# Reordered prologue steps for sequences 0 and 1, and V weights and bias staged through ytok with ScalarE copies

A Trainium2 kernel in raw Bass, reviewed for correctness before it was run.

## The reference

~~~python
import numpy as np
import jax
import jax.numpy as jnp
def _softmax(x, axis=-1):
    return jax.nn.softmax(x, axis=axis)
def _gelu(x):
    return jax.nn.gelu(x, approximate=True)
def _silu(x):
    return jax.nn.silu(x)
def _sigmoid(x):
    return jax.nn.sigmoid(x)
def _layernorm(x, axis=-1, eps=1e-05):
    m = jnp.mean(x, axis=axis, keepdims=True)
    v = jnp.var(x, axis=axis, keepdims=True)
    return (x - m) / jnp.sqrt(v + eps)
def _scatter_add(tgt, idx, src, axis=0):
    return tgt.at[idx].add(src)
def _segment_sum(src, seg, n):
    return jax.ops.segment_sum(src, seg, n)
kernel_name = 'mk_seq_postln_d1_jaxref_r4_7eecaf'
def setup_inputs(seed: int=0):
    np.random.seed(seed)
    _w = jnp.asarray
    def _L0_attn_setup():
        import jax, jax.numpy as jnp
        import numpy as np
        D_MODEL = 256
        N_HEADS = 16
        HEAD_DIM = D_MODEL // N_HEADS
        WINDOW = 128
        LOCAL_BLOCK = 64
        LATENT_TOKENS = 64
        LATENT_D = 64
        LATENT_HEADS = 4
        LATENT_HD = LATENT_D // LATENT_HEADS
        NEG = -1000000000.0
        def _local_attention(q, k, v):
            B, H, S, hd = q.shape
            bs = min(S, max(WINDOW, LOCAL_BLOCK))
            nb = S // bs
            w = WINDOW
            L = bs + w - 1
            k_pad = jnp.pad(k, ((0, 0), (0, 0), (w - 1, 0), (0, 0)))
            v_pad = jnp.pad(v, ((0, 0), (0, 0), (w - 1, 0), (0, 0)))
            starts = jnp.arange(nb) * bs
            idx = starts[:, None] + jnp.arange(L)[None, :]
            kb = k_pad[:, :, idx]
            vb = v_pad[:, :, idx]
            qb = q.reshape(B, H, nb, bs, hd)
            q_pos = starts[:, None] + jnp.arange(bs)[None, :]
            k_gpos = starts[:, None] + jnp.arange(L)[None, :] - (w - 1)
            dist = q_pos[:, :, None] - k_gpos[:, None, :]
            allowed = (dist > 0) & (dist <= w) & (k_gpos[:, None, :] >= 0)
            scale = 1.0 / np.sqrt(hd)
            scores = jnp.einsum('bhnqd,bhnkd->bhnqk', qb, kb) * scale
            scores = jnp.where(allowed, scores, NEG)
            attn = jax.nn.softmax(scores, axis=-1)
            attn = jnp.where(allowed.any(-1)[None, None, :, :, None], attn, 0.0)
            out = jnp.einsum('bhnqk,bhnkd->bhnqd', attn, vb)
            return out.reshape(B, H, S, hd)
        key = jax.random.key(seed)
        ks = jax.random.split(key, 14)
        B, S = (2, 1024)
        s = 0.02
        f32 = jnp.float32
        return {'x': jax.random.normal(ks[0], (B, S, D_MODEL), f32), 'qkv_w': jax.random.normal(ks[1], (D_MODEL, 3 * D_MODEL), f32) * s, 'qkv_b': jnp.zeros((3 * D_MODEL,), f32), 'rq_w': jax.random.normal(ks[2], (D_MODEL, LATENT_D), f32) * s, 'rq_b': jnp.zeros((LATENT_D,), f32), 'rkv_w': jax.random.normal(ks[3], (D_MODEL, 2 * LATENT_D), f32) * s, 'rkv_b': jnp.zeros((2 * LATENT_D,), f32), 'rout_w': jax.random.normal(ks[4], (LATENT_D, D_MODEL), f32) * s, 'rout_b': jnp.zeros((D_MODEL,), f32), 'out_w': jax.random.normal(ks[5], (D_MODEL, D_MODEL), f32) * s, 'out_b': jnp.zeros((D_MODEL,), f32), 'gl_w': jax.random.normal(ks[6], (HEAD_DIM, 1), f32) * s, 'gr_w': jax.random.normal(ks[7], (HEAD_DIM, 1), f32) * s}
    _L0_attn_in = _L0_attn_setup()
    def _L0_ffn_setup():
        import jax, jax.numpy as jnp
        import numpy as np
        EPS = 1e-08
        def _ternary_linear(x, w):
            alpha = jnp.mean(jnp.abs(w))
            w_t = jnp.sign(w) * (jnp.abs(w) > 0.5 * alpha).astype(w.dtype)
            w_q = w + jax.lax.stop_gradient(w_t - w)
            d = x.shape[-1]
            rms = jnp.sqrt(jnp.sum(x * x, axis=-1, keepdims=True)) / jnp.sqrt(jnp.asarray(d, x.dtype))
            x_norm = x / (rms + EPS)
            return jnp.einsum('bsd,fd->bsf', x_norm, w_q)
        key = jax.random.key(seed)
        k1, k2, k3 = jax.random.split(key, 3)
        d_model, d_ff = (256, 1024)
        B, S = (4, 1024)
        x = jax.random.normal(k1, (B, S, d_model), dtype=jnp.float32)
        w_up = jax.random.normal(k2, (d_ff, d_model), dtype=jnp.float32) * 0.02
        w_down = jax.random.normal(k3, (d_model, d_ff), dtype=jnp.float32) * 0.02
        return {'x': x, 'w_up': w_up, 'w_down': w_down}
    _L0_ffn_in = _L0_ffn_setup()
    _d = {'L0_attn_x': _L0_attn_in['x'], 'L0_attn_qkv_w': _L0_attn_in['qkv_w'], 'L0_attn_qkv_b': _L0_attn_in['qkv_b'], 'L0_attn_rq_w': _L0_attn_in['rq_w'], 'L0_attn_rq_b': _L0_attn_in['rq_b'], 'L0_attn_rkv_w': _L0_attn_in['rkv_w'], 'L0_attn_rkv_b': _L0_attn_in['rkv_b'], 'L0_attn_rout_w': _L0_attn_in['rout_w'], 'L0_attn_rout_b': _L0_attn_in['rout_b'], 'L0_attn_out_w': _L0_attn_in['out_w'], 'L0_attn_out_b': _L0_attn_in['out_b'], 'L0_attn_gl_w': _L0_attn_in['gl_w'], 'L0_attn_gr_w': _L0_attn_in['gr_w'], 'L0_ffn_w_up': _L0_ffn_in['w_up'], 'L0_ffn_w_down': _L0_ffn_in['w_down']}
    _x0 = _d['L0_attn_x']
    _d['L0_attn_x'] = jax.random.normal(jax.random.fold_in(jax.random.key(seed), 1), (16, 512, 256), dtype=_x0.dtype)
    del _x0
    return _d
def reference(L0_attn_x, L0_attn_qkv_w, L0_attn_qkv_b, L0_attn_rq_w, L0_attn_rq_b, L0_attn_rkv_w, L0_attn_rkv_b, L0_attn_rout_w, L0_attn_rout_b, L0_attn_out_w, L0_attn_out_b, L0_attn_gl_w, L0_attn_gr_w, L0_ffn_w_up, L0_ffn_w_down):
    def _L0_attn_ref(x, qkv_w, qkv_b, rq_w, rq_b, rkv_w, rkv_b, rout_w, rout_b, out_w, out_b, gl_w, gr_w):
        import jax, jax.numpy as jnp
        import numpy as np
        D_MODEL = 256
        N_HEADS = 16
        HEAD_DIM = D_MODEL // N_HEADS
        WINDOW = 128
        LOCAL_BLOCK = 64
        LATENT_TOKENS = 64
        LATENT_D = 64
        LATENT_HEADS = 4
        LATENT_HD = LATENT_D // LATENT_HEADS
        NEG = -1000000000.0
        def _local_attention(q, k, v):
            B, H, S, hd = q.shape
            bs = min(S, max(WINDOW, LOCAL_BLOCK))
            nb = S // bs
            w = WINDOW
            L = bs + w - 1
            k_pad = jnp.pad(k, ((0, 0), (0, 0), (w - 1, 0), (0, 0)))
            v_pad = jnp.pad(v, ((0, 0), (0, 0), (w - 1, 0), (0, 0)))
            starts = jnp.arange(nb) * bs
            idx = starts[:, None] + jnp.arange(L)[None, :]
            kb = k_pad[:, :, idx]
            vb = v_pad[:, :, idx]
            qb = q.reshape(B, H, nb, bs, hd)
            q_pos = starts[:, None] + jnp.arange(bs)[None, :]
            k_gpos = starts[:, None] + jnp.arange(L)[None, :] - (w - 1)
            dist = q_pos[:, :, None] - k_gpos[:, None, :]
            allowed = (dist > 0) & (dist <= w) & (k_gpos[:, None, :] >= 0)
            scale = 1.0 / np.sqrt(hd)
            scores = jnp.einsum('bhnqd,bhnkd->bhnqk', qb, kb) * scale
            scores = jnp.where(allowed, scores, NEG)
            attn = jax.nn.softmax(scores, axis=-1)
            attn = jnp.where(allowed.any(-1)[None, None, :, :, None], attn, 0.0)
            out = jnp.einsum('bhnqk,bhnkd->bhnqd', attn, vb)
            return out.reshape(B, H, S, hd)
        B, S, D = x.shape
        qkv = x @ qkv_w + qkv_b
        q, k, v = jnp.split(qkv, 3, axis=-1)
        def heads(t):
            return t.reshape(B, S, N_HEADS, HEAD_DIM).transpose(0, 2, 1, 3)
        local = _local_attention(heads(q), heads(k), heads(v))
        chunk = -(-S // min(LATENT_TOKENS, S))
        nlat = S // chunk
        pooled = x.reshape(B, nlat, chunk, D).mean(axis=2)
        chunk_ids = jnp.arange(S) // chunk
        rq = (x @ rq_w + rq_b).reshape(B, S, LATENT_HEADS, LATENT_HD).transpose(0, 2, 1, 3)
        rkv = pooled @ rkv_w + rkv_b
        rk, rv = jnp.split(rkv, 2, axis=-1)
        rk = rk.reshape(B, nlat, LATENT_HEADS, LATENT_HD).transpose(0, 2, 1, 3)
        rv = rv.reshape(B, nlat, LATENT_HEADS, LATENT_HD).transpose(0, 2, 1, 3)
        lscale = 1.0 / np.sqrt(LATENT_HD)
        lscores = jnp.einsum('bhsd,bhld->bhsl', rq, rk) * lscale
        lat_allowed = jnp.arange(nlat)[None, :] < chunk_ids[:, None]
        lscores = jnp.where(lat_allowed[None, None], lscores, NEG)
        lattn = jax.nn.softmax(lscores, axis=-1)
        lattn = jnp.where(lat_allowed.any(-1)[None, None, :, None], lattn, 0.0)
        lat_out = jnp.einsum('bhsl,bhld->bhsd', lattn, rv)
        lat_out = lat_out.transpose(0, 2, 1, 3).reshape(B, S, LATENT_D)
        remote = lat_out @ rout_w + rout_b
        remote_h = remote.reshape(B, S, N_HEADS, HEAD_DIM).transpose(0, 2, 1, 3)
        gate = jax.nn.sigmoid(local @ gl_w + remote_h @ gr_w)
        mixed = gate * local + (1.0 - gate) * remote_h
        mixed = mixed.transpose(0, 2, 1, 3).reshape(B, S, D)
        return mixed @ out_w + out_b
    def _L0_ffn_ref(x, w_up, w_down):
        import jax, jax.numpy as jnp
        import numpy as np
        EPS = 1e-08
        def _ternary_linear(x, w):
            alpha = jnp.mean(jnp.abs(w))
            w_t = jnp.sign(w) * (jnp.abs(w) > 0.5 * alpha).astype(w.dtype)
            w_q = w + jax.lax.stop_gradient(w_t - w)
            d = x.shape[-1]
            rms = jnp.sqrt(jnp.sum(x * x, axis=-1, keepdims=True)) / jnp.sqrt(jnp.asarray(d, x.dtype))
            x_norm = x / (rms + EPS)
            return jnp.einsum('bsd,fd->bsf', x_norm, w_q)
        h = jax.nn.gelu(_ternary_linear(x, w_up), approximate=False)
        return _ternary_linear(h, w_down)
    x = L0_attn_x
    x = _layernorm(x + _L0_attn_ref(x, L0_attn_qkv_w, L0_attn_qkv_b, L0_attn_rq_w, L0_attn_rq_b, L0_attn_rkv_w, L0_attn_rkv_b, L0_attn_rout_w, L0_attn_rout_b, L0_attn_out_w, L0_attn_out_b, L0_attn_gl_w, L0_attn_gr_w), axis=-1)
    x = _layernorm(x + _L0_ffn_ref(x, L0_ffn_w_up, L0_ffn_w_down), axis=-1)
    return x
_drawn_inputs = setup_inputs
def setup_inputs(seed=0):
    import zlib
    import numpy as np
    out = dict(_drawn_inputs(seed))
    spreads = {'L0_attn_qkv_b': (0.0, 0.504),
     'L0_attn_rq_b': (0.0, 0.8),
     'L0_attn_rkv_b': (0.0, 0.8),
     'L0_attn_rout_b': (0.0, 0.532),
     'L0_attn_out_b': (0.0, 0.1)}
    factors = {'L0_attn_qkv_w': 8.0,
     'L0_attn_rq_w': 8.0,
     'L0_attn_rkv_w': 8.0,
     'L0_attn_rout_w': 8.0,
     'L0_attn_gl_w': 8.0,
     'L0_attn_gr_w': 8.0}
    for name, (base, spread) in spreads.items():
        noise = np.random.default_rng([zlib.crc32(name.encode()), seed]).standard_normal(out[name].shape)
        drawn = base * np.exp(spread * noise) if base else spread * noise
        out[name] = jnp.asarray(drawn.astype(out[name].dtype))
    for name, factor in factors.items():
        out[name] = (out[name] * factor).astype(out[name].dtype)
    return out
~~~

## The kernel before

This version passed the check below.

Parts that the change does not touch are left out, as marked.

~~~python
from contextlib import ExitStack
import numpy as np
import concourse.bass as bass
from concourse import mybir
ALU = mybir.AluOpType
ACT = mybir.ActivationFunctionType
F32 = mybir.dt.float32
BF16 = mybir.dt.bfloat16
F16 = mybir.dt.float16
X = mybir.AxisListType.X
RADD = bass.bass_isa.ReduceOp.add
P = 128
NEG = -1.0e30
EPS = 1e-5
B, S, D = 16, 512, 256
H, HD = 16, 16
LH, LHD, LAT = 4, 16, 64
LD = LH * LHD
F = 1024
NB = S // P
KT = D // P
FT = F // P
CHUNK = S // LAT
SCALE = float(HD) ** -0.5
LSCALE = float(LHD) ** -0.5
VW = HD + 2
RW = D + H
PVW = 32
QPART = (0, 0, 0, 1, 1, 2)
KPART = (0, 1, 2, 0, 1, 0)
ROWS = HD * len(QPART)
STACKED = 16 * 2 * len(QPART)
EXC, PAD = ROWS, ROWS + 1
MAXR = ROWS + 2
KA, KB = ROWS + 2, ROWS + 4
GT = 32
NG = P // GT
BAND = GT + P
HG = H // 4
NU = HG * NB
NPT = 3
MH = 3
NM = -(-NB * H // MH)
A_STEPS = 16
A_OF = [[v for v in range(NM) if v * A_STEPS // NM == u] for u in range(A_STEPS + 2)]
T_AT = (9, A_STEPS)
T_AFTER = (-(-NB * H // 2 // MH) - 1, NM - 1)
NR = 3
TRAIL = 2
NP_VEC, NF_VEC = 5, 17
X_T, QK, LAT_IN, LAT_SCORES, LAT_EXP, VALUES, LAT_NORM, LAT_T, LAT_O, REMOTE = 0, 1, 5, 6, 7, 9, 13, 14, 16, 17
NSTEP_P = REMOTE + NB // 2
GATE, MIX_T, OUT, NORM, XN_T, XN_HI, XN_LO, UP = 0, 1, 2, 4, 6, 8, 9, 10
END = UP + FT
SECOND_HALF = (
    ("P", X_T), ("F", GATE), ("P", QK), ("P", QK + 1), ("P", QK + 2), ("P", QK + 3), ("F", MIX_T),
    ("P", LAT_IN), ("F", OUT), ("F", OUT + 1), ("P", LAT_SCORES), ("F", NORM), ("P", VALUES),
    ("F", NORM + 1), ("P", LAT_EXP), ("P", VALUES + 1), ("F", XN_T), ("F", XN_T + 1), ("F", XN_HI),
    ("P", LAT_EXP + 1), ("F", XN_LO), ("P", VALUES + 2), ("F", UP), ("F", UP + 1), ("P", VALUES + 3),
    ("P", LAT_NORM), ("F", UP + 2), ("P", LAT_T), ("F", UP + 3), ("P", LAT_T + 1), ("F", UP + 4),
    ("P", LAT_O), ("F", UP + 5), ("P", REMOTE), ("F", UP + 6), ("P", REMOTE + 1), ("F", UP + 7), ("F", END))
STEPS_P = [k for phase, k in SECOND_HALF if phase == "P"]
assert sorted(STEPS_P) == list(range(NSTEP_P))
assert [k for phase, k in SECOND_HALF if phase == "F"] == list(range(END + 1))
STAT_AT = 3
FIRST_HALF = NU + 2
R_RQ, R_RKV, R_LS, R_V, R_LT, R_LO, R_REM = 6, 7, 8, 10, 14, 16, 17
P_RESULTS = {k: [] for k in range(NSTEP_P)} | {X_T: [0, 1], LAT_IN: [R_RKV, R_RQ], LAT_O: [R_LO]}
P_RESULTS |= {QK + c: [2 + c] for c in range(4)} | {LAT_SCORES: [R_LS, R_LS + 1]}
P_RESULTS |= {VALUES + b: [R_V + b] for b in range(NB)} | {LAT_T + t: [R_LT + t] for t in range(2)}
P_RESULTS |= {REMOTE + i: [R_REM + i, R_REM + i + NB // 2] for i in range(NB // 2)}
F_RESULTS = {GATE: [("O", HG - 1)], OUT: [("F", 2)], OUT + 1: [("F", 3)], END: [("F", 14)]}
F_RESULTS |= {UP + f: [("F", 6 + f)] for f in range(FT)}
PREP, SUMS, TERNARY, UP_T, DOWN_T = range(5)
def order_of_attention(i):
    order = [("S", i, 0)]
    for u in range(FIRST_HALF):
        if u + 1 < NU:
            order.append(("S", i, u + 1))
        following = [("A", i + 1, v) for v in A_OF[u] if v or i == 0] if i + 1 < B else []
        order += following[:1]
        if u >= 2:
            order.append(("PV", i, u - 2))
        order += following[1:]
        if u >= 7 and (u - 7) % NB == 0 and (u - 7) // NB < HG - 1:
            order.append(("O", i, (u - 7) // NB))
        order += [("T", i + 1, t) for t in range(2) if u == T_AT[t] and i + 1 < B]
    return order
def order_of_second_half(i):
    order = [(phase, i if phase == "F" else i + 2, k) for phase, k in SECOND_HALF if phase == "F" or i + 2 < B]
    return order + ([("A", i + 2, 0)] if i + 2 < B else []) + [("LAST", i, 0)]
def order_of_prologue():
    order = [("P", 0, k) for k in (X_T, QK, QK + 1, QK + 2, QK + 3, LAT_IN)] + [("W", 0, PREP)]
    order += [("P", 0, k) for k in (VALUES, VALUES + 1, VALUES + 2, VALUES + 3)] + [("W", 0, SUMS)]
    order += [("P", 1, k) for k in (X_T, QK, QK + 1, QK + 2, QK + 3)]
    between = [("P", 0, k) for k in (LAT_SCORES, LAT_EXP, LAT_EXP + 1, LAT_NORM, LAT_T, LAT_T + 1, LAT_O, REMOTE,
                                     REMOTE + 1)]
    between += [("P", 1, k) for k in (LAT_IN, VALUES, VALUES + 1, VALUES + 2, VALUES + 3)]
    order += between[:4]
    between = between[4:]
    for v in range(NM):
        order.append(("A", 0, v))
        if v % 2 == 1 and between:
            order.append(between.pop(0))
        order += [("T", 0, t) for t in range(2) if v == T_AFTER[t] + 1 or v == T_AFTER[t] == NM - 1]
    order += between + [("W", 0, TERNARY)]
    order += [("P", 1, k) for k in (LAT_SCORES, LAT_EXP, LAT_EXP + 1, LAT_NORM)] + [("W", 0, UP_T), ("W", 0, DOWN_T)]
    return order + [("P", 1, k) for k in (LAT_T, LAT_T + 1, LAT_O, REMOTE, REMOTE + 1)]
PROLOGUE = order_of_prologue()
def bank_uses():
    steps = list(PROLOGUE)
    for i in range(B):
        steps += order_of_attention(i) + order_of_second_half(i)
    work, work_used, p, p_used, p_done = {}, [0, 0], {}, [0] * 4, {}
    for phase, i, k in steps:
        for result in [(phase, k)] if phase in "ATO" else F_RESULTS.get(k, []) if phase == "F" else []:
            slot = sum(work_used) % 2
            work[(i,) + result] = slot, work_used[slot]
            work_used[slot] += 1
        for result in P_RESULTS[k] if phase == "P" else []:
            bank = sum(p_used) % 4
            p[i, result] = bank, p_used[bank]
            p_used[bank] += 1
            p_done[i] = list(p_used)
    return work, p, p_done
WORK_USE, P_USE, P_DONE = bank_uses()
# ... lines 127 to 152 left out
def build(nc, x, qkv_w, qkv_b, rq_w, rq_b, rkv_w, rkv_b, rout_w, rout_b, out_w, out_b, gl_w, gr_w,
          w_up, w_down, out):
    with ExitStack() as ctx:
        def sb(name, shape, dt=F32):
            return ctx.enter_context(nc.sbuf_tensor(name, shape, dt))
        def sem(name):
            return ctx.enter_context(nc.semaphore(name))
# ... lines 160 to 169 left out
        wqk = sb("wqk", [P, KT, 2 * D])
        wv = sb("wv", [P, KT, H, VW])
        wrq = sb("wrq", [P, KT, LD])
        wrk = sb("wrk", [P, KT, LD])
# ... lines 174 to 179 left out
        brv = sb("brv", [P, LD])
        bv = sb("bv", [P, H, VW])
        brem = sb("brem", [P, RW])
        bout = sb("bout", [P, D])
        glb = sb("glb", [P, HD])
        grb = sb("grb", [P, HD])
        wup_t = sb("wup_t", [P, KT, F], F16)
        wdn_t = sb("wdn_t", [P, FT, D], F16)
# ... lines 188 to 208 left out
        gate = sb("gate", [P, 5, NB, H])
        ytok = sb("ytok", [P, NB, D])
        stats = sb("stats", [P, NB, 6])
        mv = sb("mv", [P, NB, 2])
        rs = sb("rs", [P, 5, NB])
        nbias = sb("nbias", [P, NB])
        x1 = sb("x1", [P, NB, D])
        mixT = sb("mixT", [P, KT, S])
        xnT = sb("xnT", [P, 2, KT, S], F16)
        hbuf = sb("hbuf", [P, 2, S])
        tern_up = sb("tern_up", [P, 2, S])
        h_hi = sb("h_hi", [P, NR, S], F16)
        h_lo = sb("h_lo", [P, NR, S], F16)
        nat_all = sb("nat", [P, FT * D + KT * F])
        mixed = x1
        xn = mixT[:, :, :].rearrange("p t n -> p (t n)").rearrange("p (b d) -> p b d", b=NB)
        lat_p = Pt[:, 0, :, :].rearrange("p b (h l) -> p b h l", h=LH)
        qk_rest = Pt[:, 0:2, :, :].rearrange("p k a b -> p (k a b)").rearrange("p (t n) -> p t n", t=4)
        lat_pT = Pt[:, 2, :, :].rearrange("p b (t n) -> p b t n", t=2)
        h_sum = oT
        work = ctx.enter_context(nc.psum_tensor("work", [P, 2, 512], F32))
        scores = ctx.enter_context(nc.psum_tensor("scores", [P, 2, 2, 512], F32))
        oacc = ctx.enter_context(nc.psum_tensor("oacc", [P, 2, 512], F32))
        parts_dram = nc.dram_tensor("parts_scratch", [3, 2, P, 2 * S], BF16, kind="Internal").ap()
        nmax_dram = nc.dram_tensor("nmax_scratch", [2, H, S], BF16, kind="Internal").ap()
        passed = sem("passed")
        wqk_in = sem("wqk_in")
        bqk_in = sem("bqk_in")
        w_in = sem("w_in")
        ff_in = sem("ff_in")
        ones_set = sem("ones_set")
        wide_set = sem("wide_set")
        wqk_ready = sem("wqk_ready")
        consts = sem("consts")
        alpha_part = sem("alpha_part")
        alpha_all = sem("alpha_all")
        tern = sem("tern")
        tern_T = sem("tern_T")
        wt_done = sem("wt_done")
        prep_done = sem("prep_done")
        q_consts = sem("q_consts")
        stack_consts = sem("stack_consts")
        pool_chain = sem("pool_chain")
        vec_chain = sem("vec_chain")
        x_in = sem("x_in")
        xres_in = sem("xres_in")
        xres_done = sem("xres_done")
        w_full = [sem(f"w_full{k}") for k in range(2)]
        w_taken = [sem(f"w_taken{k}") for k in range(2)]
        p_full = [sem(f"p_full{k}") for k in range(4)]
        p_taken = [sem(f"p_taken{k}") for k in range(4)]
        p_vec = sem("p_vec")
        pooled_in = sem("pooled_in")
        rk_ready = sem("rk_ready")
# ... lines 263 to 308 left out
        START = Seq(0, 0, 0), Seq(1, 1, 0)
# ... lines 310 to 315 left out
        wqk_raw = xres[:, :, :].rearrange("p b d -> p (b d)").rearrange("p (t n) -> p t n", t=KT)
        def in_pairs(stack):
            flat = stack[:, :, :].rearrange("p h n -> p (h n)") if len(stack.shape) == 3 else stack[:, :]
            return flat.bitcast(F32)
        def in_blocks(rows):
            return rows.rearrange("p (b c) -> p b c", c=P)
        ONE_PAIR = float(np.array([0x3F803F80], np.uint32).view(np.float32)[0])
        def rows_of_all(v, n):
            return bass.AP(v.tensor, v.offset, [[0, P], [1, n]])
        loads = [
            (nat[0].rearrange("p (t d) -> p t d", t=FT), w_up.rearrange("(t p) d -> p t d", p=P)),
            (nat[1].rearrange("p (t f) -> p t f", t=KT), w_down.rearrange("(t p) f -> p t f", p=P)),
            (wqk_raw, qkv_w[:, 0:2 * D].rearrange("(t p) n -> p t n", p=P)),
            (wrq[:, :, :], rq_w.rearrange("(t p) n -> p t n", p=P)),
            (wrk[:, :, :], rkv_w[:, 0:LD].rearrange("(t p) n -> p t n", p=P)),
            (wrv[:, :, :], rkv_w[:, LD:2 * LD].rearrange("(t p) n -> p t n", p=P)),
            (wout[:, :, :], out_w.rearrange("(t p) n -> p t n", p=P)),
            (wro[0:LD, 0:D], rout_w),
            (wro[LD:2 * LD, 0:D], rout_w),
            (brq[0:LD, :], rq_b.rearrange("(p a) -> p a", a=1)),
            (brq[LD:2 * LD, :], rq_b.rearrange("(p a) -> p a", a=1)),
            (brk[0:LD, :], rkv_b[0:LD].rearrange("(p a) -> p a", a=1)),
            (brk[LD:2 * LD, :], rkv_b[0:LD].rearrange("(p a) -> p a", a=1)),
            (brv[:, :], rows_of_all(rkv_b[LD:2 * LD], LD)),
            (bv[:, :, 0:HD], bass.AP(qkv_b.tensor, qkv_b.offset + 2 * D, [[0, P], [HD, H], [1, HD]])),
            (brem[:, 0:D], rows_of_all(rout_b, D)),
            (bout[:, :], rows_of_all(out_b, D)),
            (glb[:, :], rows_of_all(gl_w, HD)),
            (grb[:, :], rows_of_all(gr_w, HD)),
        ] + [(wv[:, t, :, 0:HD], qkv_w[t * P:(t + 1) * P, 2 * D:3 * D].rearrange("p (h d) -> p h d", h=H))
             for t in range(KT)]
        ff_loads, wqk_load, loads = loads[:2], loads[2], loads[3:]
        bqk_loads = [(bqk[h:P:H // 2, :], qkv_b[0:2 * D].rearrange("(t h d) -> h d t", t=4, d=HD)[h])
                     for h in range(H // 2)]
        W_ALL, W_FF, W_BQK = 16 * len(loads), 16 * len(ff_loads), 16 * len(bqk_loads)
        def wait_alone(eng, semaphore, value):
            eng.wait_ge(semaphore, value)
            eng.sem_inc(passed, 1)
        @block.sync
        def _(sp):
            xs = x.rearrange("s (b p) d -> s p b d", p=P)
            outs = out.rearrange("s (b p) d -> s p b d", p=P)
            def of_seq(t, i):
                return t[i] if isinstance(i, int) else t[bass.ds(i, 1)].squeeze(0)
            def load_x(s):
                if not s.first:
                    wait_alone(sp, pooled_sums, count(s, 1, -1))
                sp.dma_start(xtok[:, :, :], of_seq(xs, s.i)).then_inc(x_in, 16)
            def load_xres(s):
                if s.first:
                    wait_alone(sp, wqk_ready, 4)
                else:
                    for t in range(2):
                        slot, k = work_use(s.before(), "F", 2 + t)
                        wait_alone(sp, w_taken[slot], k + 1)
                sp.dma_start(xres[:, :, :], of_seq(xs, s.i)).then_inc(xres_in, 16)
            def restack(s):
# ... lines 373 to 376 left out
                for k in range(2):
# ... lines 378 to 382 left out
                    for r in range(len(QPART)):
# ... lines 384 to 386 left out
                        sp.dma_start(stack, parts_dram[(QPART, KPART)[k][r], k].rearrange(
                            "(d h) n -> d (h n)", d=HD)).then_inc(stacks_in[s.par], 16)
            def move_max(s):
                for t in range(2):
# ... lines 391 to 397 left out
            def store_before(s):
                wait_alone(sp, y_ready, count(s, NB, -1))
                sp.dma_start(of_seq(outs, s.i - 1), ytok[:, :, :]).then_inc(y_out, 16)
            def body(s):
                later = s.second_next()
# ... lines 403 to 411 left out
            with nc.allow_non_contiguous_dma(reason="bias columns, a few hundred elements"):
                load_x(Seq(0, 0, 0))
                sp.dma_start(*wqk_load).then_inc(wqk_in, 16)
                for dst, src in loads:
                    sp.dma_start(dst, src).then_inc(w_in, 16)
            load_x(Seq(1, 1, 0))
            for dst, src in ff_loads:
# ... lines 419 to 429 left out
        def _(pool):
# ... lines 431 to 438 left out
            link(pool.tensor_copy(identb[:, :], ident[:, :]))
            pool.sem_inc(consts, 1)
            link(pool.memset(wv[:, :, :, HD:VW], 0.0))
            link(pool.memset(bv[:, :, HD:VW], 1.0))
            link(pool.memset(rv_bd[:, :, :], 0.0))
            link(pool.memset(diag_mask[:, :, :], 1.0))
# ... lines 445 to 458 left out
            link(pool.memset(power[:, :, :], 0.5))
            pool.sem_inc(consts, 1)
            link(pool.memset(in_pairs(Qs[0])[EXC:PAD + 1], 0.0))
            def rest_of_consts():
# ... lines 463 to 477 left out
                link(pool.memset(dead[0:1, 0, :], 1.0))
                pool.memset(live[0:CHUNK, 0, :], 0.0).then_inc(consts, 1)
            def exclude():
                k_rows, q_rows = Ks[0][EXC:PAD + 1, :], Qs[0][EXC:PAD + 1, :, :]
# ... lines 482 to 490 left out
            def p_step(s, k):
                if k in (QK, QK + 1, QK + 2, LAT_IN):
                    t = min(k - QK, 3)
                    if k == LAT_IN:
                        pool.wait_ge(rk_ready, count(s, 1, 0))
                        pool.tensor_tensor(lat_bd[:, :, :], rk_sb[:, :].unsqueeze(1).to_broadcast([P, LH, LAT]),
# ... lines 497 to 513 left out
            def f_step(s, k):
# ... lines 515 to 519 left out
                if k == XN_HI:
                    for b in range(NB):
                        pool.wait_ge(rstd_inv, count(s, 2, b // 2))
                        pool.tensor_scalar(x1[:, b, :], ytok[:, b, :], mv[:, b, 0:1], rs[:, 4, b:b + 1],
                                           ALU.subtract, ALU.mult).then_inc(x1_ready, 1)
                if UP <= k < END:
# ... lines 526 to 534 left out
            def w_step(j):
                if j == PREP:
                    pool.wait_ge(part2, 4)
                    exclude()
                    pool.wait_ge(q_consts, 1)
                    rest_of_consts()
                    pool.wait_ge(consts, 3)
                if j == SUMS:
                    link(pool.memset(Vp[:, :, :, H * VW:], 0.0))
                    pool.sem_inc(q_consts, 1)
# ... lines 545 to 574 left out
        def _(act):
            def p_step(s, k):
                if k == X_T:
                    for t in range(KT):
                        bank, n = p_use(s, t)
                        act.wait_ge(p_full[bank], n + 1)
                        if not s.first:
                            for b in range(NB):
                                last, m = p_use(s.before(), R_V + b)
                                act.wait_ge(p_full[last], m + 1)
                        nc.scalar.activation(xT[:, t, :], p_bank(bank), ACT.Copy).then_inc(p_taken[bank], 1)
                if QK <= k < QK + 4:
                    t = k - QK
                    bank, n = p_use(s, 2 + t)
                    act.wait_ge(p_full[bank], n + 1)
                    if t == 0 and not s.first:
                        act.wait_ge(parts_out, count(s, 2, -1) * 48)
                    nc.scalar.activation(parts[:, 0, t, :], p_bank(bank), ACT.Identity,
                                         bias=bqk[:, t:t + 1]).then_inc(part0, 1)
                if k == LAT_IN:
                    for t in range(4):
                        bank, n = p_use(s, 2 + t)
                        act.wait_ge(p_taken[bank], n + 1)
                        nc.scalar.activation(parts[:, 1, t, :], qk_rest[:, t, :], ACT.Copy).then_inc(part1, 1)
                        if t == 0:
                            bank, n = p_use(s, R_RKV)
                            act.wait_ge(pooled_sums, count(s, 1, 0))
                            nc.scalar.activation(pooled[:, :, :].rearrange("p t l -> p (t l)"),
                                                 p_bank(bank)[:, S // 2:S // 2 + KT * LAT], ACT.Copy
                                                 ).then_inc(pooled_in, 1)
                if LAT_EXP <= k < LAT_EXP + 2:
                    b2 = k - LAT_EXP
                    bank, n = p_use(s, R_LS + b2)
                    act.wait_ge(p_taken[bank], n + 1)
                    lp = lat_p[:, 2 * b2:2 * b2 + 2, :, :].rearrange("p b h l -> p (b h l)")
                    nc.scalar.activation(lp, lp, ACT.Exp, scale=LSCALE).then_inc(lat_exp, 1)
                if LAT_T <= k < LAT_T + 2:
                    t = k - LAT_T
                    bank, n = p_use(s, R_LT + t)
                    act.wait_ge(p_full[bank], n + 1)
                    nc.scalar.activation(lat_pT[:, 2 * t:2 * t + 2, :, :].rearrange("p b t n -> p (b t n)"),
                                         p_bank(bank), ACT.Copy).then_inc(p_taken[bank], 1)
                if k == LAT_O:
                    bank, n = p_use(s, R_LO)
                    act.wait_ge(p_full[bank], n + 1)
                    nc.scalar.activation(lat_oT[:, :], p_bank(bank)[:, 0:S // 2], ACT.Copy
                                         ).then_inc(p_taken[bank], 1)
            def max_high(s, t):
# ... lines 623 to 626 left out
                nc.scalar.activation(nmaxT[:, 0, 2 * P * t:2 * P * (t + 1)], work[0:H, slot, 0:2 * P],
                                     ACT.Copy).then_inc(nmax_hi, 1)
            def copy_o(s, hg):
                act.wait_ge(pv_done, count(s, NU, NB * hg + NB - 1))
                if hg > 0:
                    slot, k = work_use(s, "O", hg - 1)
                    act.wait_ge(w_full[slot], k + 1)
                nc.scalar.activation(oT[:, :], oacc[:, hg % 2, :], ACT.Copy).then_inc(oT_ready, 1)
            def weights(s, u):
                slot, k = score_use(s, u)
# ... lines 637 to 646 left out
            def f_step(s, k):
# ... lines 648 to 651 left out
                if k == MIX_T:
                    for t in range(KT):
                        act.wait_ge(mix_T, count(s, KT, t))
                        nc.scalar.activation(mixT[:, t, :], oacc[:, t, :], ACT.Copy).then_inc(mixT_in, 1)
                if NORM <= k < NORM + 2:
                    if k == NORM:
# ... lines 658 to 660 left out
                    for b in range(2 * (k - NORM), 2 * (k - NORM) + 2):
                        nc.scalar.activation(xn[:, b, :], ytok[:, b, :], ACT.Identity, scale=rs[:, 2, b:b + 1],
                                             bias=nbias[:, b:b + 1]).then_inc(xn_ready, 1)
                if k == XN_HI:
                    for t in range(KT):
                        act.wait_ge(xn_T, count(s, KT, t))
                        nc.scalar.activation(xnT[:, 0, t, :], oacc[:, t, :], ACT.Copy).then_inc(xn_hi, 1)
                if UP <= k < END:
                    t = k - UP
# ... lines 670 to 677 left out
                        act.wait_ge(w_taken[slot], n + 1)
                    else:
                        gelu.then_inc(h_act, 1)
                        act.wait_ge(h_act, count(s, FT - 1, t - 1))
                    nc.scalar.activation(h_sum[:, :] if t == 0 else work[:, slot, :], hbuf[:, t % 2, :],
                                         ACT.Square).then_inc(h_sq, 1)
            def body(s):
                for u in range(FIRST_HALF):
                    if u < NU:
                        weights(s, u)
                    if u >= 6 and (u - 6) % NB == 0 and (u - 6) // NB < HG - 1:
                        copy_o(s, (u - 6) // NB)
                    if not s.last:
                        for t in range(2):
                            if u == T_AT[t]:
                                max_high(s.next(), t)
                copy_o(s, HG - 1)
                later = s.second_next()
                for phase, k in SECOND_HALF:
                    if phase == "F":
                        f_step(s, k)
                    elif later.exists:
                        p_step(later, k)
            def w_step(j):
                if j == SUMS:
                    act.wait_ge(ff_in, W_FF)
                    for k in range(2):
                        nc.scalar.activation(ternary[k], nat[k], ACT.Abs, accum_out=alpha[:, 2 + k:3 + k]
                                             ).then_inc(alpha_part, 1)
                if j in (UP_T, DOWN_T):
                    k = j - UP_T
                    act.wait_ge(tern_T, k + 1)
                    for a in range(2):
                        for b in range(2):
                            if k == 0:
                                ins = nc.scalar.activation(wup_t[:, a, 512 * b:512 * b + 512],
                                                           (work, oacc)[a][:, b, :], ACT.Copy)
                            else:
                                ins = nc.scalar.activation(
                                    wdn_t[:, 4 * b:4 * b + 4, a * P:(a + 1) * P],
                                    (work, oacc)[a][:, b, :].rearrange("p (t n) -> p t n", n=P), ACT.Copy)
                            ins.then_inc(wt_done, 1)
            with nc.allow_non_contiguous_dma(reason="bias columns, a few hundred elements"):
                for dst, src in bqk_loads:
                    act.dma_start(dst, src).then_inc(bqk_in, 16)
            act.wait_ge(wqk_in, 16)
            for c in range(4):
                nc.scalar.activation(wqk[:, :, c * P:(c + 1) * P].rearrange("p t (d h) -> p t d h", d=HD),
                                     wqk_raw[:, :, c * P:(c + 1) * P].rearrange("p t (h d) -> p t d h", d=HD),
                                     ACT.Copy).then_inc(wqk_ready, 1)
            for phase, i, k in PROLOGUE:
                if phase == "W":
                    w_step(k)
                elif phase == "T":
                    max_high(START[0], k)
                elif phase == "P":
                    if (i, k) == (0, QK):
                        act.wait_ge(bqk_in, W_BQK)
                    p_step(START[i], k)
            over_sequences(body)
        @block.vector
        def _(dve):
            links = [0]
            def link(ins):
                links[0] += 1
                ins.then_inc(vec_chain, 1)
                dve.wait_ge(vec_chain, links[0])
            nc.vector.memset(in_pairs(Ks[0])[0:ROWS, 0:P // 2], 0.0)
            link(nc.vector.memset(in_pairs(Ks[0])[ROWS:P], ONE_PAIR))
            nc.vector.memset(in_pairs(Ks[0])[EXC:PAD + 1], 0.0).then_inc(wide_set, 1)
            nc.vector.memset(in_pairs(Ks[1])[0:ROWS, 0:P // 2], 0.0).then_inc(ones_set, 1)
            def prepare():
                dve.wait_ge(w_in, W_ALL)
                dve.wait_ge(consts, 2)
                tmp = ytok[:, 0, :].rearrange("p (h d) -> p h d", h=H)
                gl3 = glb[:, :].unsqueeze(1).to_broadcast([P, H, HD])
                gr3 = grb[:, :].unsqueeze(1).to_broadcast([P, H, HD])
                rem3 = brem[:, 0:D].rearrange("p (h d) -> p h d", h=H)
                wro3 = wro[:, 0:D].rearrange("p (h d) -> p h d", h=H)
                for w3, o in [(wv[:, t, :, 0:HD], wv[:, t, :, HD + 1:VW]) for t in range(KT)] + \
                             [(bv[:, :, 0:HD], bv[:, :, HD + 1:VW])]:
                    link(nc.vector.tensor_tensor(tmp, w3, gl3, ALU.mult))
                    link(nc.vector.tensor_reduce(o, tmp, X, ALU.add))
                link(nc.vector.tensor_tensor(tmp, rem3, gr3, ALU.mult))
                link(nc.vector.tensor_reduce(brem[:, D:RW], tmp, X, ALU.add))
                link(nc.vector.tensor_tensor(tmp, wro3, gr3, ALU.mult))
                nc.vector.tensor_reduce(wro[:, D:RW], tmp, X, ALU.add).then_inc(prep_done, 1)
            def w_step(j):
                if j == PREP:
                    prepare()
                if j == TERNARY:
                    dve.wait_ge(alpha_all, 1)
                    nc.vector.tensor_scalar(alpha[:, 0:2], alpha[:, 4:6], 0.5 / (F * D), None, ALU.mult)
                    link(nc.vector.tensor_scalar(alpha[:, 6:8], alpha[:, 4:6], -0.5 / (F * D), None, ALU.mult))
                    for k in range(2):
                        link(nc.vector.tensor_scalar(below, nat[k], alpha[:, 6 + k:7 + k], None, ALU.is_lt))
                        nc.vector.scalar_tensor_tensor(out=ternary[k], in0=nat[k], scalar=alpha[:, k:k + 1],
                                                       in1=below, op0=ALU.is_gt, op1=ALU.subtract
# ... lines 776 to 785 left out
            def p_step(s, k):
                def take(u):
                    bank, n = p_use(s, u)
                    dve.wait_ge(p_full[bank], n + 1)
                    return bank, n
                if k == LAT_SCORES:
                    p_links[0] = 0
                if QK <= k < QK + 4:
                    t = k - QK
                    bank, n = take(2 + t)
                    dve.wait_ge(part0, count(s, 4, t))
                    nc.vector.scalar_tensor_tensor(out=qk_rest[:, t, :], in0=p_bank(bank),
                                                   scalar=bqk[:, t:t + 1], in1=parts[:, 0, t, :],
                                                   op0=ALU.add, op1=ALU.subtract).then_inc(p_taken[bank], 1)
                if k == LAT_IN:
                    bank, n = take(R_RQ)
                    nc.vector.tensor_scalar(rqT[:, :], p_bank(bank)[:, 0:S // 2], brq[:, :], None, ALU.add
# ... lines 803 to 814 left out
                    dve.sem_inc(rk_ready, 1)
                if LAT_EXP <= k < LAT_EXP + 2:
                    b2 = k - LAT_EXP
                    bank, n = take(R_LS + b2)
                    if b2 == 0:
# ... lines 820 to 824 left out
                    nc.vector.tensor_tensor(
                        lat_p[:, blocks, :, :].rearrange("p b h l -> p (b h) l"),
                        p_bank(bank).rearrange("p (g l) -> p g l", l=LAT),
                        lat_st[:, 0, blocks, :].rearrange("p b h -> p (b h)").unsqueeze(2).to_broadcast(
                            [P, 2 * LH, LAT]), ALU.add).then_inc(p_taken[bank], 1)
                if VALUES <= k < VALUES + NB:
                    b = k - VALUES
                    bank, n = take(R_V + b)
                    nc.vector.tensor_tensor(Vp[:, s.par, b, 0:H * VW], p_bank(bank)[:, 0:H * VW],
                                            bv[:, :, :].rearrange("p h d -> p (h d)"), ALU.add
                                            ).then_inc(p_taken[bank], 1)
                if k == LAT_NORM:
                    if s.first:
                        dve.wait_ge(consts, 3)
                    dve.wait_ge(lat_exp, count(s, 2, 1))
                    flat = lat_p[:, :, :, :].rearrange("p b h l -> p (b h) l")
# ... lines 841 to 847 left out
                    assert p_links[0] == NP_VEC
                if REMOTE <= k < REMOTE + NB // 2:
                    for b in (k - REMOTE, k - REMOTE + NB // 2):
                        bank, n = take(R_REM + b)
                        nc.vector.tensor_tensor(rem[:, s.par, b, :], p_bank(bank)[:, 0:RW], brem[:, :], ALU.add
# ... lines 853 to 873 left out
            def f_step(s, k):
# ... lines 875 to 886 left out
                if k == GATE:
# ... lines 888 to 892 left out
                    z, e, ng, r, a = (gate[:, j, :, :] for j in range(5))
                    done(nc.vector.tensor_tensor(e, o_tok[:, :, :, HD], dead[:, :, :], ALU.add))
                    done(nc.vector.reciprocal(r, e))
                    done(nc.vector.tensor_tensor(a, o_tok[:, :, :, HD + 1], r, ALU.mult))
                    nc.vector.tensor_tensor(z, a, rem[:, s.par, :, D:RW], ALU.add).then_inc(gate_z, 1)
                    dve.wait_ge(gate_e, count(s, 1, 0))
# ... lines 899 to 906 left out
                    for b in range(NB):
                        nc.vector.tensor_tensor(mixed[:, b, :].rearrange("p (h d) -> p h d", h=H),
                                                o_tok[:, b, :, 0:HD],
                                                a[:, b, :].unsqueeze(2).to_broadcast([P, H, HD]), ALU.mult)
                        rv = rem[:, s.par, b, 0:D].rearrange("p (h d) -> p h d", h=H)
                        nc.vector.tensor_tensor(rv, rv, ng[:, b, :].unsqueeze(2).to_broadcast([P, H, HD]),
                                                ALU.mult).then_inc(mix_part, 1)
                        if b > 0:
                            add_parts(b - 1)
                    add_parts(NB - 1)
                if OUT <= k < OUT + 2:
# ... lines 918 to 923 left out
                    blocks = slice(2 * t, 2 * t + 2)
                    nc.vector.tensor_tensor(ytok[:, blocks, :].rearrange("p b d -> p (b d)"),
                                            work[:, slot, :],
                                            xres[:, blocks, :].rearrange("p b d -> p (b d)"), ALU.add
# ... lines 928 to 989 left out
            def finish_before(s, u):
                if u == 0:
                    dve.wait_ge(y2_ready, count(s, 1, -1))
                if u < NB:
                    nc.vector.bn_stats(stats[:, u, :], ytok[:, u, :]).then_inc(y2_vec, 1)
                if u == NB:
                    wait_alone(dve, y2_vec, count(s, NB + 2, -3))
# ... lines 997 to 1043 left out
        def _(pe):
# ... lines 1045 to 1083 left out
            def p_step(s, k):
# ... lines 1085 to 1148 left out
                if VALUES <= k < VALUES + NB:
                    b = k - VALUES
                    bank = bank_p(s, R_V + b)
                    product(p_bank(bank)[:, 0:H * VW], lambda t: xT[:, t, b * P:(b + 1) * P],
                            lambda t: wv[:, t, :, :].rearrange("p h d -> p (h d)")).then_inc(p_full[bank], 1)
                if k == LAT_T:
                    pe.wait_ge(lat_norm, count(s, 1, 0))
# ... lines 1156 to 1183 left out
            def max_scores(s, v):
                if v == 0:
                    pe.wait_ge(stacks_in[s.par], (s.half + 1) * STACKED)
                if v == 0 and s.i < 2:
                    if s.first:
                        pe.wait_ge(q_consts, 1)
                        pe.wait_ge(consts, 3)
                    else:
                        pe.wait_ge(stack_consts, 32)
# ... lines 1193 to 1349 left out
            def body(s):
# ... lines 1351 to 1355 left out
                for phase, i, k in order_of_attention(s.i) + order_of_second_half(s.i):
                    step(phase, near[i], k)
            pe.wait_ge(consts, 1)
            for phase, i, k in PROLOGUE:
                if phase == "W":
                    w_step(k)
                else:
                    if phase == "P" and i == 0:
                        if QK <= k < QK + 4:
                            pe.wait_ge(wqk_ready, k - QK + 1)
                        if k == LAT_IN:
                            pe.wait_ge(w_in, W_ALL)
                            pe.wait_ge(consts, 2)
                        if k == VALUES:
                            pe.wait_ge(prep_done, 1)
                        if k == LAT_SCORES:
                            pe.wait_ge(consts, 3)
                    step(phase, START[i], k)
            over_sequences(body)
INPUTS = ["L0_attn_x", "L0_attn_qkv_w", "L0_attn_qkv_b", "L0_attn_rq_w", "L0_attn_rq_b", "L0_attn_rkv_w",
          "L0_attn_rkv_b", "L0_attn_rout_w", "L0_attn_rout_b", "L0_attn_out_w", "L0_attn_out_b",
          "L0_attn_gl_w", "L0_attn_gr_w", "L0_ffn_w_up", "L0_ffn_w_down"]
def kernel(**inputs):
# ... lines 1379 to 1382 left out
    for name in INPUTS:
        a = np.ascontiguousarray(inputs[name])
        arrays[name] = a
        args.append(nc.dram_tensor(name, a.shape, mybir.dt.from_np(a.dtype), kind="ExternalInput").ap())
    out = nc.dram_tensor("y", (B, S, D), F32, kind="ExternalOutput").ap()
# ... lines 1388 to 1391 left out
~~~

## The change

The V weights and V bias are now loaded with long contiguous rows into the idle `ytok` buffer. ScalarE then spreads them into the strided `wv` and `bv` layouts, replacing DMAs with 64-byte runs. The prologue is reordered so that sequence 0's latent softmax and transposes, and sequence 1's projections, come before the weight sums. That lets sequence 1's q/k parts be split and restacked earlier, while the remaining latent and value steps fill the gaps between the max-score matmuls.

~~~diff
--- before.py
+++ after.py
@@ -90,15 +90,13 @@
     order = [(phase, i if phase == "F" else i + 2, k) for phase, k in SECOND_HALF if phase == "F" or i + 2 < B]
     return order + ([("A", i + 2, 0)] if i + 2 < B else []) + [("LAST", i, 0)]
 def order_of_prologue():
     order = [("P", 0, k) for k in (X_T, QK, QK + 1, QK + 2, QK + 3, LAT_IN)] + [("W", 0, PREP)]
-    order += [("P", 0, k) for k in (VALUES, VALUES + 1, VALUES + 2, VALUES + 3)] + [("W", 0, SUMS)]
-    order += [("P", 1, k) for k in (X_T, QK, QK + 1, QK + 2, QK + 3)]
-    between = [("P", 0, k) for k in (LAT_SCORES, LAT_EXP, LAT_EXP + 1, LAT_NORM, LAT_T, LAT_T + 1, LAT_O, REMOTE,
-                                     REMOTE + 1)]
-    between += [("P", 1, k) for k in (LAT_IN, VALUES, VALUES + 1, VALUES + 2, VALUES + 3)]
-    order += between[:4]
-    between = between[4:]
+    order += [("P", 0, VALUES + b) for b in range(NB)]
+    order += [("P", 0, k) for k in (LAT_SCORES, LAT_EXP, LAT_EXP + 1, LAT_NORM)] + [("P", 1, X_T)]
+    order += [("P", 0, LAT_T), ("P", 0, LAT_T + 1)]
+    order += [("P", 1, k) for k in (QK, QK + 1, QK + 2, QK + 3, LAT_IN)] + [("W", 0, SUMS)]
+    between = [("P", 0, k) for k in (LAT_O, REMOTE, REMOTE + 1)] + [("P", 1, VALUES + b) for b in range(NB)]
     for v in range(NM):
         order.append(("A", 0, v))
         if v % 2 == 1 and between:
             order.append(between.pop(0))
@@ -234,8 +232,9 @@
         passed = sem("passed")
         wqk_in = sem("wqk_in")
         bqk_in = sem("bqk_in")
         w_in = sem("w_in")
+        wv_in = sem("wv_in")
         ff_in = sem("ff_in")
         ones_set = sem("ones_set")
         wide_set = sem("wide_set")
         wqk_ready = sem("wqk_ready")
@@ -336,15 +335,14 @@
             (brq[LD:2 * LD, :], rq_b.rearrange("(p a) -> p a", a=1)),
             (brk[0:LD, :], rkv_b[0:LD].rearrange("(p a) -> p a", a=1)),
             (brk[LD:2 * LD, :], rkv_b[0:LD].rearrange("(p a) -> p a", a=1)),
             (brv[:, :], rows_of_all(rkv_b[LD:2 * LD], LD)),
-            (bv[:, :, 0:HD], bass.AP(qkv_b.tensor, qkv_b.offset + 2 * D, [[0, P], [HD, H], [1, HD]])),
+            (ytok[:, 3, :], rows_of_all(qkv_b[2 * D:3 * D], D)),
             (brem[:, 0:D], rows_of_all(rout_b, D)),
             (bout[:, :], rows_of_all(out_b, D)),
             (glb[:, :], rows_of_all(gl_w, HD)),
             (grb[:, :], rows_of_all(gr_w, HD)),
-        ] + [(wv[:, t, :, 0:HD], qkv_w[t * P:(t + 1) * P, 2 * D:3 * D].rearrange("p (h d) -> p h d", h=H))
-             for t in range(KT)]
+        ] + [(ytok[:, 1 + t, :], qkv_w[t * P:(t + 1) * P, 2 * D:3 * D]) for t in range(KT)]
         ff_loads, wqk_load, loads = loads[:2], loads[2], loads[3:]
         bqk_loads = [(bqk[h:P:H // 2, :], qkv_b[0:2 * D].rearrange("(t h d) -> h d t", t=4, d=HD)[h])
                      for h in range(H // 2)]
         W_ALL, W_FF, W_BQK = 16 * len(loads), 16 * len(ff_loads), 16 * len(bqk_loads)
@@ -698,8 +696,16 @@
                         f_step(s, k)
                     elif later.exists:
                         p_step(later, k)
             def w_step(j):
+                if j == PREP:
+                    act.wait_ge(w_in, W_ALL)
+                    act.wait_ge(consts, 2)
+                    for t in range(KT):
+                        nc.scalar.activation(wv[:, t, :, 0:HD], ytok[:, 1 + t, :].rearrange("p (h d) -> p h d", h=H),
+                                             ACT.Copy).then_inc(wv_in, 1)
+                    nc.scalar.activation(bv[:, :, 0:HD], ytok[:, 3, :].rearrange("p (h d) -> p h d", h=H),
+                                         ACT.Copy).then_inc(wv_in, 1)
                 if j == SUMS:
                     act.wait_ge(ff_in, W_FF)
                     for k in range(2):
                         nc.scalar.activation(ternary[k], nat[k], ACT.Abs, accum_out=alpha[:, 2 + k:3 + k]
@@ -746,10 +752,9 @@
             link(nc.vector.memset(in_pairs(Ks[0])[ROWS:P], ONE_PAIR))
             nc.vector.memset(in_pairs(Ks[0])[EXC:PAD + 1], 0.0).then_inc(wide_set, 1)
             nc.vector.memset(in_pairs(Ks[1])[0:ROWS, 0:P // 2], 0.0).then_inc(ones_set, 1)
             def prepare():
-                dve.wait_ge(w_in, W_ALL)
-                dve.wait_ge(consts, 2)
+                dve.wait_ge(wv_in, KT + 1)
                 tmp = ytok[:, 0, :].rearrange("p (h d) -> p h d", h=H)
                 gl3 = glb[:, :].unsqueeze(1).to_broadcast([P, H, HD])
                 gr3 = grb[:, :].unsqueeze(1).to_broadcast([P, H, HD])
                 rem3 = brem[:, 0:D].rearrange("p (h d) -> p h d", h=H)
~~~

## The check

The check is the build for the chip, then a run in the instruction-level simulator with its race detector on. The run must end, and the outputs must be finite and agree with the reference within bounds. The ways it can end:

A. it passes
B. a data race: two accesses to the same memory (SBUF, PSUM or DRAM) that nothing orders, a PSUM bank conflict among them
C. a semaphore race: a wait that different increments can meet, or an increment or clear that is not ordered with a wait and can change what the wait sees
D. deadlock or hang: instructions wait on each other for ever, whether the build finds the cycle, the simulator stops, or the run times out
E. NaN or inf turns up in an output or on the way
F. wrong values: finite, but they differ from the reference by more than the check allows
G. a read of memory that was never written or still holds another tile's data, or an access out of bounds
H. the build refuses the kernel: no space, an operand or instruction that the hardware rules do not allow, or a check of the builder such as low-precision accumulation
I. the chip stops the program with an error

## The review, before the run

**Staging through `ytok`.** The loads fill `ytok[:, 1:4, :]`, while `tmp` in `prepare` is `ytok[:, 0, :]`, so the two are disjoint.
- ScalarE waits `w_in` at `W_ALL`. The list keeps the same length, so the count is unchanged.
- ScalarE also waits `consts` at 2, which the pool raises before its prologue loop, so there is no cycle.
- `wv_in` gets KT + 1 = 3 increments and VectorE waits for 3. PE's VALUES still waits `prep_done`, which follows that wait.
- The pool's memsets touch columns HD:VW, and the copies touch 0:HD.
- The next `ytok` write shown is VectorE's OUT step, which follows VectorE's own `wv_in` wait. This part is safe.

**P banks.** `bank_uses` walks the same `PROLOGUE` that PE, ScalarE, VectorE and the pool walk. The new result numbers are:
- P0: X_T 0–1, QK 2–5, LAT_IN 6–7, VALUES 8–11, LAT_SCORES 12–13.
- P1 X_T 14–15, P0 LAT_T 16–17, P1 QK 18–21, P1 LAT_IN 22–23.
- P0 LAT_O 24, REMOTE 25–28, P1 VALUES 29–32.

Producers and consumers agree, and no P-bank wait is on a later step.

**`xT`.** X_T of sequence 1 waits for the four `R_V` results of sequence 0, which still precede it. Safe.

**`Pt` aliases.** `lat_p` is `Pt[:, 0]`, `qk_rest` is `Pt[:, 0:2]` and `lat_pT` is `Pt[:, 2]`. P0 LAT_T now precedes P1 QK on PE, and VectorE writes `qk_rest` only after `p_full` of P1 QK. The transposes have therefore read `lat_p` first. `lat_pT` survives until LAT_O. This is better than the old order, which put P0's `lat_p` between the write and the read of P1's `qk_rest`.

**`parts`, `rqT`, `lat_bd`.** ScalarE's QK waits `parts_out` of sequence 0. `rqT` and `lat_bd` are last read by P0 LAT_SCORES, which precedes P1 LAT_IN on PE. Safe.

**SUMS moved later.** The `Vp` padding memset and the second `q_consts` increment still come before any attention. Of `q_consts` and `consts`, `max_scores` waits for no more than 1 and 3. Safe.

**`rv_bd`: least trust.** This is the block-diagonal latent V. The pool zeroes it once with `rv_bd[:, :, :]`. Three axes fit partition, head pair and column, and leave no axis for `s.par`, unlike `rem` and `Vp`. It must be filled from the `R_RKV` bank plus `brv` in VectorE's LAT_IN step (body left out), and read by PE in LAT_O.

Previously every LAT_O came before the next sequence's LAT_IN. `SECOND_HALF` keeps that property, and so did the old `between`. Now `("P", 1, LAT_IN)` stands before the A loop, while `("P", 0, LAT_O)` is popped only after `("A", 0, 1)`. VectorE thus refills `rv_bd` for sequence 1 while sequence 0 has yet to use it.

Possible orderings between that write and that read:
- LAT_O is result 24 in bank 0. Its predecessor is result 20, P1 QK+2, which VectorE takes before it starts P1 LAT_IN.
- The `lat_pT` copies are results 16–17, which are earlier still.
- A(0,0) and A(0,1) are the first two uses of the two `work` slots, so they need no `w_taken`. Their `stacks_in` wait concerns sequence 0.
- Any `rk_ready` or `lat_bd` wait for sequence 0 is already met at count 1.
- In the other direction, VectorE's P1 LAT_IN waits only for results 22 and 23, which PE issues before LAT_O.

Nothing in either direction orders VectorE's write of `rv_bd` against PE's read, so the race detector should report it. Without the report, sequence 0 would mostly multiply its latent weights by sequence 1's values, giving finite but wrong output. The escape is that `rv_bd` is double-buffered or written elsewhere in lines not shown, which the three-axis memset makes unlikely.

**Build, NaN.** The new copies are ordinary FP32 three-dimensional SBUF patterns. All staged bytes are loaded before use.

Chances: A 0.19, B 0.62, C 0.02, D 0.03, E 0.01, F 0.10, G 0.01, H 0.01, I 0.01.

Forecast: B

## The result

The version failed with a data race.

~~~text
RaceCondition: Single-core race (core 0)
READ(rv_bd) without proper synchronization with prior op WRITE(rv_bd) which is DVE instruction #40, but this READ is only synchronized with DVE instructions through #37.
Prior Instruction I-5661 : DVE TensorScalarPtr wait:S[p_full2]>=6 out=[dt.float32@rv_bd_set:[[64, 64], [32, 2], [1, 16]]] in=[dt.float32@scores_set+1088:[[2048, 64], [32, 2], [1, 16]], 0.125, dt.float32@brv_set:[[64, 64], [32, 2], [1, 16]]] op0=AluOpType.mult reverse0=False op1=AluOpType.add reverse1=False apply_transpose=False is_tensor_scalar_addr=False is_scalar_tensor_tensor=True is_tensor_tensor_scan=False negate_second_output=False 
Current Instruction I-9948 :  PE Matmult wait:S[p_taken0]>=6 out=[dt.float32@scores_set:[[2048, 32], [1, 256]]] in=[dt.float32@Pt_set+2048:[[3072, 128], [256, 2], [1, 128]], dt.float32@rv_bd_set:[[64, 128], [1, 32]]] start_tensor_calc=True stop_tensor_calc=True tile_size=(128, 32) tile_position=(0, 0) 
~~~

## The repair

A later version passed the same check. Against the failing version:

~~~diff
--- before.py
+++ after.py
@@ -88,20 +88,20 @@
     return order
 def order_of_second_half(i):
     order = [(phase, i if phase == "F" else i + 2, k) for phase, k in SECOND_HALF if phase == "F" or i + 2 < B]
     return order + ([("A", i + 2, 0)] if i + 2 < B else []) + [("LAST", i, 0)]
 def order_of_prologue():
     order = [("P", 0, k) for k in (X_T, QK, QK + 1, QK + 2, QK + 3, LAT_IN)] + [("W", 0, PREP)]
     order += [("P", 0, VALUES + b) for b in range(NB)]
     order += [("P", 0, k) for k in (LAT_SCORES, LAT_EXP, LAT_EXP + 1, LAT_NORM)] + [("P", 1, X_T)]
     order += [("P", 0, LAT_T), ("P", 0, LAT_T + 1)]
-    order += [("P", 1, k) for k in (QK, QK + 1, QK + 2, QK + 3, LAT_IN)] + [("W", 0, SUMS)]
-    between = [("P", 0, k) for k in (LAT_O, REMOTE, REMOTE + 1)] + [("P", 1, VALUES + b) for b in range(NB)]
+    order += [("P", 1, QK + c) for c in range(4)] + [("P", 0, LAT_O), ("P", 1, LAT_IN), ("W", 0, SUMS)]
+    between = [("P", 0, k) for k in (REMOTE, REMOTE + 1)] + [("P", 1, VALUES + b) for b in range(NB)]
     for v in range(NM):
         order.append(("A", 0, v))
         if v % 2 == 1 and between:
             order.append(between.pop(0))
         order += [("T", 0, t) for t in range(2) if v == T_AFTER[t] + 1 or v == T_AFTER[t] == NM - 1]
     order += between + [("W", 0, TERNARY)]
     order += [("P", 1, k) for k in (LAT_SCORES, LAT_EXP, LAT_EXP + 1, LAT_NORM)] + [("W", 0, UP_T), ("W", 0, DOWN_T)]
     return order + [("P", 1, k) for k in (LAT_T, LAT_T + 1, LAT_O, REMOTE, REMOTE + 1)]
 PROLOGUE = order_of_prologue()
~~~

## Why

The fault lies in two lines of the new `order_of_prologue`. One places `LAT_IN` of sequence 1 before the max-score loop, in `for k in (QK, QK + 1, QK + 2, QK + 3, LAT_IN)`. The other leaves `LAT_O` of sequence 0 in `between = [("P", 0, k) for k in (LAT_O, REMOTE, REMOTE + 1)]`. `LAT_O` is that list's first entry, so it is popped inside the A loop, at `v == 1`.

`LAT_IN` refills `rv_bd`, and `LAT_O` reads it. The tool message gives `rv_bd` a row of 64 elements. The write covers `[32, 2], [1, 16]` of it, and the read covers 32 columns from column 0. The row holds two blocks of 32 columns and no second copy for another sequence. The old `between` put `LAT_O` of sequence 0 before `LAT_IN` of sequence 1, so one copy was enough.

Counting results through the failing `PROLOGUE` identifies both instructions:

- P0 `X_T` takes 0–1, `QK` 2–5, `LAT_IN` 6–7, `VALUES` 8–11 and `LAT_SCORES` 12–13.
- P1 `X_T` takes 14–15, P0 `LAT_T` 16–17 and P1 `QK` 18–21.
- P1 `LAT_IN` takes 22 (`R_RKV`) and 23 (`R_RQ`). P0 `LAT_O` takes 24.

Result 22 is the sixth use of bank 2, which is the message's `wait:S[p_full2]>=6` on the VectorE write. So that write is sequence 1's refill.

Result 24 is the seventh use of bank 0, so PE waits for six takes, the message's `wait:S[p_taken0]>=6`. The matmul reads `Pt_set+2048`, which is `lat_pT`, so it is sequence 0's `LAT_O`.

The sixth take of bank 0 is result 20, P1 `QK + 2`. VectorE takes result 21 and writes `rqT` after that, before the refill. This fits "only synchronized with DVE instructions through #37" against write #40. Matching each number to an instruction is an inference, because part of the VectorE code is left out.

The other direction is open too. VectorE's refill waits for results 22 and 23, which PE issues before `LAT_O`. Nothing makes it wait for `LAT_O`: the message lists the write as the prior instruction and the read as the current one. Adding only a PE wait on the refill would remove the race report but fix the wrong order, since sequence 0 would then use sequence 1's values.

The repair moves `("P", 0, LAT_O)` between P1 `QK + 3` and `("P", 1, LAT_IN)`, and drops it from `between`. `LAT_O` becomes result 22, P1 `R_RKV` becomes 23 and `R_RQ` becomes 24.

VectorE's refill must now see the sixth `p_full` of bank 3. PE posts that from a product issued after `LAT_O`. The Trainium skill's TensorE page states that matmuls start and complete in program order, so `LAT_O` has finished reading by then.

The first write is ordered as well. `LAT_O` needs the fifth take of bank 2, result 18, and VectorE makes that take after sequence 0's `LAT_IN`. The `lat_pT` copies are results 16 and 17, and PE has already waited for both takes to reuse banks 0 and 1 for results 20 and 21.

This cures the fault: the right values are read, and no extra semaphore is added. Writing the QK steps as `QK + c` changes nothing. The `ytok` staging, the `wv_in` semaphore and the later SUMS are the same in the later version, which passes, so they were not the cause.

The detector stopped at this report, so the values that the failing order would have produced were not run.

## On a chip

Yes, it would very likely do harm: VectorE could refill `rv_bd` while PE is still at A(0,0) or A(0,1), and sequence 0's latent output would then use sequence 1's values, finite and with no error raised. This rests on the code's waits and on the Trainium skill's architecture page, which says engines run independently and that unsynchronised access to the same memory is a real hazard; it was not run on a chip.

## The review in hindsight

The review was right on letter, buffer and pair of instructions. What decided it was asking which operands carry `s.par` and which do not. It read the single copy out of the three-axis memset of `rv_bd`, then checked whether `LAT_O` still preceded the next `LAT_IN` in the new list.

It then counted results instead of stopping at suspicion. Result 24 in bank 0 behind result 20, and the refill behind result 22, are exactly the `p_taken0` and `p_full2` waits in the message. It also checked the reverse direction, VectorE waiting on PE, and found no order there either.

It left open that `rv_bd` might be double-buffered in lines not shown. The tool message rules that out: the row has 64 elements, and one sequence's write touches both of its 32-column blocks. The places it closed as safe (the `ytok` staging, `wv_in` and the later SUMS) are borne out by the later version, which keeps them and passes.

## What to carry to other kernels

When steps of two sequences are reordered, list every buffer that has no per-sequence index, and check that the last read for the earlier sequence still comes before the first write for the later one. When the reader and the writer are on different engines, the reader's program order protects such a buffer only if the writer waits, directly or through a chain, on something posted once that read has completed. Count the bank or semaphore uses in the new order to see what each wait really covers. If the order itself is reversed, restore it or give each sequence its own copy, since a wait that only holds the earlier sequence's read behind the later sequence's write would keep the wrong data.
